# A change to a kernel

A Trainium2 kernel in Tile. Each change is traced through the code before it is run; then its result is given, and at the end why.

## The inputs

From the reference program:

~~~python
kernel_name = 'mk_adaln_d2_jaxref_r8_197e6f'
~~~

The reference program's inputs, by name, type and shape:

~~~text
L0_attn_x: float32 [16, 256, 128]
L0_attn_Wqkv: float32 [128, 384]
L0_attn_bqkv: float32 [384]
L0_attn_Wout: float32 [128, 128]
L0_attn_bout: float32 [128]
L0_attn_rel_emb: float32 [511, 8]
L0_ffn_router_w: float32 [128, 16]
L0_ffn_router_b: float32 [16]
L0_ffn_gate_up_proj: float32 [16, 128, 256]
L0_ffn_gate_up_bias: float32 [16, 256]
L0_ffn_down_proj: float32 [16, 128, 128]
L0_ffn_down_bias: float32 [16, 128]
L0_c: float32 [16, 128]
L0_wmod: float32 [128, 768]
L1_attn_Wk: float32 [128, 1024]
L1_attn_Wv: float32 [128, 1024]
L1_attn_Wo: float32 [1024, 128]
L1_attn_gate: float32 [16, 2]
L1_attn_freqs: float32 [16, 64]
L1_ffn_W_r: float32 [128, 128]
L1_ffn_W_k: float32 [128, 128]
L1_ffn_W_v: float32 [128, 128]
L1_ffn_mu_r: float32 [128]
L1_ffn_mu_k: float32 [128]
L1_c: float32 [16, 128]
L1_wmod: float32 [128, 768]
~~~

## The kernel

This version passes the check below. Parts that the changes do not touch are left out, as marked.

~~~python
import math
from contextlib import ExitStack
import concourse.bass as bass
import concourse.tile as tile
from concourse import mybir
from concourse.bass import ts
from concourse.masks import make_identity
from concourse._compat import with_exitstack
F32 = mybir.dt.float32
# ... lines 10 to 22 stand in the diff
GONE = -3.0e38
HD = 1024
NJ = HD // P
PHASE = 10.0
ROUND = 12582912.0
TWO_PI = 2.0 * math.pi
TWO_PI_IN = 6.283185
PI_IN = 3.1415925
TWO_PI_HI = 6.28125
TWO_PI_LO = TWO_PI - TWO_PI_HI
@with_exitstack
def tile_adaln_two_layers(ctx: ExitStack, tc: tile.TileContext, a: dict, out: bass.AP):
# ... lines 35 to 74 stand in the diff
        t = sp.tile(shape, F32, tag=name, name=name)
        nc.sync.dma_start(t, src)
        return t
    cT = [load_setup("cT0", [P, B], a["c0T"])]
    wmod = [load_setup("wmod0", [P, 6 * D], a["wmod0"])]
    cT.append(load_setup("cT1", [P, B], a["c1T"]))
    wmod.append(load_setup("wmod1", [P, 6 * D], a["wmod1"]))
    x = []
    for b in range(B):
        t = const.tile([P, NIT, D], F32, tag=f"x{b}", name=f"x{b}")
        x.append(t)
    def load_x(b):
# ... lines 87 to 113 stand in the diff
        nc.sync.dma_start(gates[i * 64 : (i + 1) * 64], by_parity[i].partition_broadcast(64))
    wr_now = load("wr_now", [P, D], a["WrT"])
    wk_now = load("wk_now", [P, D], a["WkT"])
    w_v = load("w_v", [P, D], a["WvT"])
    mu_r = load("mu_r", [P, 1], a["mu_r"])
    mu_k = load("mu_k", [P, 1], a["mu_k"])
    def gated(dst, src, tag):
        shape = list(dst.shape)
        sign = sp.tile(shape, F32, tag=f"{tag}_sign", name=f"{tag}_sign")
        nc.vector.tensor_scalar(sign, src, 0.0, 2.0, ALU.is_ge, ALU.mult)
        size = sp.tile(shape, F32, tag=f"{tag}_size", name=f"{tag}_size")
        nc.vector.scalar_tensor_tensor(size, sign, 1.0, src, ALU.subtract, ALU.mult)
        nc.vector.tensor_scalar(size, size, 0.25, None, ALU.max)
        nc.vector.scalar_tensor_tensor(dst, sign, 1.0, size, ALU.subtract, ALU.mult)
    mod, rows = [], []
    for n in range(2):
        sig = sp.tile([P, B], F32, tag=f"silu_sig{n}", name=f"silu_sig{n}")
        nc.scalar.activation(sig, cT[n], AF.Sigmoid)
        sc = sp.tile([P, B], F32, tag=f"silu{n}", name=f"silu{n}")
        nc.vector.tensor_mul(sc, cT[n], sig)
        pm = ps_m.tile([P, 6, B], F32, tag="m", name=f"pmod{n}")
        for k in range(6):
            nc.tensor.matmul(pm[:, k, :], wmod[n][:, ts(k, D)], sc, start=True, stop=True)
        m = const.tile([P, 6, B], F32, tag=f"mod{n}", name=f"mod{n}")
        nc.vector.tensor_copy(m, pm)
        for k in (1, 4):
            nc.vector.tensor_scalar(m[:, k, :], m[:, k, :], 1.0, None, ALU.add)
        mod.append(m)
        pg = ps_m.tile([B, 2, D], F32, tag="m", name=f"pgate{n}")
        for i, k in enumerate((2, 5)):
            nc.tensor.matmul(pg[:, i, :], sc, wmod[n][:, ts(k, D)], start=True, stop=True)
        g = const.tile([B, 2, D], F32, tag=f"gate_rows{n}", name=f"gate_rows{n}")
        gated(g, pg, f"gr{n}")
        rows.append(g)
    gaT1 = const.tile([P, B], F32, tag="gaT1", name="gaT1")
# ... lines 149 to 155 stand in the diff
            for q in range(4):
                pb = ps_s.tile([P, 4, D], F32, tag="s", name=f"p_{tag}_{q}")
                for k in range(4):
                    nc.tensor.matmul(pb[:, k, :], pick[:, 4 * q + k, :], rows[n][:, i, :], start=True, stop=True)
# ... lines 160 to 165 stand in the diff
        for i in range(NIT):
            nc.vector.bn_stats(stats[:, i, :], x[b][:, i, :])
            nc.vector.bn_aggr(mv[:, i, :], stats[:, i, :])
        rstd = small.tile([P, NIT], F32, tag="rstd", name=f"rstd_{tag}_{b}")
        nc.gpsimd.tensor_scalar(rstd, mv[:, :, 1], EPS, None, ALU.add)
        nc.gpsimd.tensor_tensor(rstd, rstd, neg_half, ALU.pow)
        hn = small.tile([P, NIT, D], F32, tag="hn", name=f"hn_{tag}_{b}")
        for i in range(NIT):
            nc.vector.tensor_scalar(
                hn[:, i, :], x[b][:, i, :], mv[:, i, 0:1], rstd[:, i : i + 1], ALU.subtract, ALU.mult
            )
        pt = ps_m.tile([P, NIT, P], F32, tag="m", name=f"pln_{tag}_{b}")
        for i in range(NIT):
            nc.tensor.transpose(pt[:, i, :], hn[:, i, :], ident)
        nc.scalar.activation(
            dst,
            pt.rearrange("p i t -> p (i t)"),
            AF.Identity,
            bias=mod[n][:, shift, b : b + 1],
            scale=mod[n][:, scale, b : b + 1],
# ... lines 186 to 191 stand in the diff
            lg = logit[c]
            shape = [P, 4, NE]
            def tl(nm):
                return small.tile(shape, F32, tag=f"rt_{nm}", name=f"rt_{nm}_{c}")
            def wide(t):
# ... lines 197 to 202 stand in the diff
                at = tl("at")
                nc.vector.tensor_tensor(at, left, wide(most), ALU.is_equal)
                nc.vector.tensor_tensor(at, at, ramp.unsqueeze(1).to_broadcast(shape), ALU.mult)
                first = small.tile([P, 4], F32, tag="rt_first", name=f"rt_first_{c}_{k}")
                nc.vector.tensor_reduce(first, at, AX.X, ALU.max)
                nc.vector.tensor_tensor(at, at, wide(first), ALU.is_equal)
# ... lines 209 to 214 stand in the diff
            nc.vector.tensor_tensor(e, lg, wide(top), ALU.subtract)
            nc.scalar.activation(e, e, AF.Exp)
            nc.vector.tensor_tensor(e, e, chosen, ALU.mult)
            total = small.tile([P, 4], F32, tag="rt_total", name=f"rt_total_{c}")
# ... lines 219 to 345 stand in the diff
                psc = ps_m.tile([NE, 4, P], F32, tag="m", name=f"psc_{c}")
                for i in range(4):
                    nc.tensor.transpose(psc[:, i, :], score[c][:, i, :], ident)
                scT = mp.tile([NE, 4, P], F32, tag="scT", name=f"scT_{c}")
                nc.vector.tensor_copy(scT, psc)
                pb = ps_m.tile([P, 4, D], F32, tag="m", name=f"pbias_{c}")
                for i in range(4):
                    nc.tensor.matmul(pb[:, i, :], scT[:, i, :], b_dn, start=True, stop=True)
                acc = mp.tile([P, 4, D], F32, tag="acc", name=f"acc_{c}")
                nc.vector.tensor_copy(acc, pb)
                h2 = hT2[c].rearrange("p k t -> p (k t)")
                prev = None
                def down(e, act):
                    pd = ps_t.tile([P, 4, D], F32, tag="t", name=f"pd_{c}_{e}")
                    for i in range(4):
                        nc.tensor.matmul(pd[:, i, :], act[:, ts(i, P)], w_dn[:, e, :], start=True, stop=True)
                    for i in range(4):
                        nc.vector.scalar_tensor_tensor(
                            acc[:, i, :], pd[:, i, :], score[c][:, i, e : e + 1], acc[:, i, :], ALU.mult, ALU.add
                        )
                for e in range(NE):
                    pg = ps_s.tile([P, 512], F32, tag="s", name=f"pg_{c}_{e}")
                    nc.tensor.matmul(pg, w_gu[:, e, 0 : 2 * D : 2], h2, start=True, stop=True)
                    pu = ps_s.tile([P, 512], F32, tag="s", name=f"pup_{c}_{e}")
                    nc.tensor.matmul(pu, w_gu[:, e, 1 : 2 * D : 2], h2, start=True, stop=True)
                    g = mp3.tile([P, 512], F32, tag="g", name=f"g_{c}_{e}")
                    nc.vector.tensor_scalar(g, pg, b_gu[:, 0, e : e + 1], LIMIT, ALU.add, ALU.min)
                    u = mp3.tile([P, 512], F32, tag="u", name=f"u_{c}_{e}")
                    nc.scalar.activation(u, pu, AF.Identity, bias=b_gu[:, 1, e : e + 1])
                    sg = mp3.tile([P, 512], F32, tag="sg", name=f"sg_{c}_{e}")
                    nc.scalar.activation(sg, g, AF.Sigmoid, scale=ALPHA)
                    nc.gpsimd.tensor_scalar(u, u, LIMIT, -LIMIT, ALU.min, ALU.max)
                    nc.gpsimd.tensor_tensor(sg, g, sg, ALU.mult)
                    act = mp3.tile([P, 512], F32, tag="act", name=f"act_{c}_{e}")
                    nc.vector.scalar_tensor_tensor(act, u, 1.0, sg, ALU.add, ALU.mult)
                    if prev is not None:
                        down(*prev)
                    prev = (e, act)
                down(*prev)
                for k in range(2):
                    b = 2 * c + k
                    part = acc[:, 2 * k : 2 * k + 2, :]
                    nc.gpsimd.tensor_tensor(
                        part, part, gb0[:, b, :].unsqueeze(1).to_broadcast([P, NIT, D]), ALU.mult
# ... lines 390 to 396 stand in the diff
    before = []
    for nm, w, mu in (("r", wr_now, mu_r), ("k", wk_now, mu_k)):
        rest = const.tile([P, 1], F32, tag=f"rest_{nm}", name=f"rest_{nm}")
        nc.vector.tensor_scalar(rest, mu, -1.0, 1.0, ALU.mult, ALU.add)
        t = const.tile([P, D], F32, tag=f"w{nm}_before", name=f"w{nm}_before")
        nc.vector.tensor_scalar(t, w, rest, None, ALU.mult)
# ... lines 403 to 409 stand in the diff
        for h in range(2):
            theta = sp.tile([P, 4, T], F32, tag="theta", name=f"theta{h}")
            for k in range(4):
                nc.vector.tensor_scalar(theta[:, k, :], times, freqs[:, 4 * h + k : 4 * h + k + 1], None, ALU.mult)
            turns = sp.tile([P, 4, T], F32, tag="turns", name=f"turns{h}")
            nc.vector.tensor_scalar(turns, theta, 1.0 / TWO_PI, ROUND, ALU.mult, ALU.add)
            nc.vector.tensor_scalar(turns, turns, ROUND, None, ALU.subtract)
            for part in (TWO_PI_HI, TWO_PI_LO):
                nc.vector.scalar_tensor_tensor(theta, turns, -part, theta, ALU.mult, ALU.add)
            nc.vector.tensor_scalar(theta, theta, PI_IN, -PI_IN, ALU.min, ALU.max)
            nc.scalar.activation(rotor[:, 4 * h : 4 * h + 4, 1, :], theta, AF.Sin)
            nc.scalar.activation(turns, theta, AF.Abs)
            nc.scalar.activation(rotor[:, 4 * h : 4 * h + 4, 0, :], turns, AF.Sin, bias=half_pi, scale=-1.0)
    with tc.tile_pool(name="holo", bufs=2) as hp, tc.tile_pool(name="holo1", bufs=1) as hp1:
        phasor = []
        for i in range(2):
            t = hp1.tile([P, 2, 2, T + 1], F32, tag=f"phasor{i}", name=f"phasor{i}")
            nc.gpsimd.memset(t[:, :, :, 0:1], 0.0)
            phasor.append(t)
        def tokens(c):
            hT = hp.tile([P, 2, T], F32, tag="hT3", name=f"hT3_{c}")
            for k in range(2):
                modulated(2 * c + k, 1, 0, 1, hT[:, k, :], "a1")
            return hT
# ... lines 434 to 436 left out
        def out_project(j, m_pos, m_assoc, po):
            for i, (w, m) in enumerate(((w_pos, m_pos), (w_assoc, m_assoc))):
                for k in range(2):
                    nc.tensor.matmul(
                        po,
# ... lines 442 to 444 left out
                        stop=(j == NJ - 1 and i == 1 and k == 1),
                    )
        def holo_end(c, po):
            o = hp.tile([P, 2, T], F32, tag="oT3", name=f"oT3_{c}")
            for k in range(2):
                b = 2 * c + k
                nc.scalar.activation(o[:, k, :], po[:, ts(k, T)], AF.Identity, scale=gaT1[:, b : b + 1])
            pt = ps_m.tile([P, 2, NIT, D], F32, tag="m", name=f"pho_{c}")
            for k in range(2):
                for i in range(NIT):
                    nc.tensor.transpose(pt[:, k, i, :], o[:, k, ts(i, P)], ident)
            for k in range(2):
                b = 2 * c + k
                for i in range(NIT):
                    nc.vector.scalar_tensor_tensor(
                        x[b][:, i, :], pt[:, k, i, :], inv_sqrt_t[:, i : i + 1], x[b][:, i, :], ALU.mult, ALU.add
                    )
        for c in range(NCH):
            hT = nxt.rearrange("p k t -> p (k t)")
            po = ps_t.tile([P, 2 * T], F32, tag="t", name=f"pout_{c}")
            for j in range(NJ):
                pk = ps_s.tile([P, 2 * T], F32, tag="s", name=f"pk1_{c}_{j}")
                nc.tensor.matmul(pk, w_k1[:, ts(j, P)], hT, start=True, stop=True)
                pv = ps_s.tile([P, 2 * T], F32, tag="s", name=f"pv1_{c}_{j}")
                nc.tensor.matmul(pv, w_v1[:, ts(j, P)], hT, start=True, stop=True)
                turn = hp.tile([P, 2, T], F32, tag="turn", name=f"turn_{c}_{j}")
# ... lines 471 to 487 left out
                ):
                    bound = hp.tile(both, F32, tag=f"bound_{nm}", name=f"bound_{nm}_{c}_{j}")
                    nc.gpsimd.tensor_tensor(bound, v2, bind, ALU.mult)
                    mem = hp.tile(both, F32, tag=f"mem_{nm}", name=f"mem_{nm}_{c}_{j}")
                    nc.vector.tensor_tensor_scan(
                        mem.rearrange("p s k t -> p (s k t)"),
                        keep.rearrange("p s t -> p (s t)"),
                        bound.rearrange("p s k t -> p (s k t)"),
                        0.0,
                        ALU.mult,
                        ALU.add,
                    )
                    nc.vector.tensor_tensor(mem, mem, probe, ALU.mult)
                    res.append(mem)
                if pend is not None:
                    out_project(*pend)
                    if pend[0] == NJ - 1:
                        holo_end(c - 1, pend[3])
                pend = (j, res[0], res[1], po)
# ... lines 507 to 510 left out
    with tc.tile_pool(name="mix", bufs=2) as xp, tc.tile_pool(name="mix1", bufs=1) as xp1:
        shifted = []
        for i in range(2):
            t = xp1.tile([P, 2, T + 1], F32, tag=f"shifted{i}", name=f"shifted{i}")
            nc.gpsimd.memset(t[:, :, 0:1], 0.0)
            shifted.append(t)
        for c in range(NCH):
            hz = shifted[c % 2]
            for k in range(2):
                modulated(2 * c + k, 1, 3, 4, hz[:, k, 1:], "f1")
            pk = ps_s.tile([P, 2, T], F32, tag="s", name=f"pk2_{c}")
            nc.tensor.matmul(pk, wk_now, hz[:, :, 1:], start=True, stop=False)
            nc.tensor.matmul(pk, wk_before, hz[:, :, 0:T], start=False, stop=True)
            pr = ps_t.tile([P, 2, NIT, D], F32, tag="t", name=f"pr2_{c}")
# ... lines 525 to 531 left out
            nc.scalar.activation(ka, pk, AF.Relu)
            nc.gpsimd.tensor_tensor(ka, ka, ka, ALU.mult)
            r = xp.tile([P, 2, NIT, D], F32, tag="r", name=f"r_{c}")
            nc.scalar.activation(r, pr, AF.Sigmoid)
            pv = ps_m.tile([P, 2, NIT, D], F32, tag="m", name=f"pv2_{c}")
            for k in range(2):
                for i in range(NIT):
                    nc.tensor.matmul(pv[:, k, i, :], ka[:, k, ts(i, P)], w_v, start=True, stop=True)
            y = xp.tile([P, 2, NIT, D], F32, tag="y2", name=f"y2_{c}")
            nc.vector.tensor_tensor(y, pv, r, ALU.mult)
            for k in range(2):
                b = 2 * c + k
                nc.gpsimd.tensor_tensor(
                    y[:, k], y[:, k], gb1[:, b, :].unsqueeze(1).to_broadcast([P, NIT, D]), ALU.mult
                )
                nc.vector.tensor_tensor(y[:, k], y[:, k], x[b], ALU.add)
                nc.sync.dma_start(out[b].rearrange("(i p) d -> p i d", p=P), y[:, k])
def _layout(inputs):
# ... lines 550 to 580 stand in the diff
        "wmod1": g["L1_wmod"],
        "freqs": g["L1_attn_freqs"].reshape(NJ, P).T,
        "gate_up": g["L0_ffn_gate_up_proj"],
        "gate_up_b": g["L0_ffn_gate_up_bias"].reshape(NE, D, 2).transpose(1, 2, 0),
        "down": g["L0_ffn_down_proj"],
        "down_b": g["L0_ffn_down_bias"],
        "Wk": g["L1_attn_Wk"],
        "Wv": g["L1_attn_Wv"],
        "Wo": g["L1_attn_Wo"],
        "gate": g["L1_attn_gate"],
        "WrT": g["L1_ffn_W_r"].T,
        "WkT": g["L1_ffn_W_k"].T,
        "WvT": g["L1_ffn_W_v"].T,
        "mu_r": g["L1_ffn_mu_r"][:, None],
        "mu_k": g["L1_ffn_mu_k"][:, None],
    }
    return {k: np.ascontiguousarray(v) for k, v in a.items()}
def kernel(**inputs):
    import concourse.bacc as _bacc
    import concourse.tile as _tile
    from concourse import mybir as _mybir
    from concourse.bass_utils import run_bass_kernel_spmd as _run
    nc = _bacc.Bacc("TRN2", target_bir_lowering=False, num_devices=1)
    arrays, args = {}, {}
    for name, v in _layout(inputs).items():
        arrays[f"in_{name}_dram"] = v
        args[name] = nc.dram_tensor(
            f"in_{name}_dram", v.shape, _mybir.dt.from_np(v.dtype), kind="ExternalInput"
        ).ap()
    out = nc.dram_tensor("out_0_dram", (B, T, D), F32, kind="ExternalOutput").ap()
# ... lines 611 to 614 left out
~~~

## The check

Each version is built for the chip and then run in the instruction-level simulator with its race detector on. The run must end, and the outputs must be finite and agree with the reference within bounds. A version can fail by a data race, a semaphore race, a deadlock, NaN or inf, wrong values, a read of memory that it has not written, or a refusal by the build. The simulator fills memory that was never written with NaN and refuses most reads of bytes that still belong to an earlier tile. Tile gives a tile its slot at its first write; tiles of one tag take their slots in the order in which the code first writes them, while other ready work may be reordered; a deadlock over slots is found when the kernel is built. The race detector takes semaphore waits and drains, with what follows from them, as order. Queue order serves between TensorE's matmuls and transposes, except in the row-tile case below; on another engine it does not order a compute instruction's write after an earlier compute instruction's read, whatever the distance. It also counts as data races, when nothing orders them, two engines on one PSUM bank and 32-partition quadrant, reads included; two matmuls from different row tiles of one tiling mode into one bank and quadrant; and two Pool instructions in which different Q7 cores both read or both write the same 16 partitions, the cores being counted from each operand's start partition. A wait on an engine's compute instruction covers its earlier compute instructions. Most reads of SBUF or PSUM bytes last written under another tensor's name are refused, padding included.

## Change 1, to the kernel above

~~~diff
--- before.py
+++ after.py
@@ -10,13 +10,17 @@
 AF = mybir.ActivationFunctionType
 ALU = mybir.AluOpType
 AX = mybir.AxisListType
+ENG = mybir.EngineType
+IN_ORDER = {ENG.PE, ENG.DVE, ENG.Activation, ENG.Pool}
 P = 128
 B, T, D = 16, 256, 128
 NIT = T // P
 NCH = B // 2
 EPS = 1e-5
 NH, DH = 16, 8
-NR = 4
+NU, NS = 2, 2
+NR = NU * NS
+ONES = 16
 QSCALE = 1.0 / math.sqrt(DH)
 NE, TOPK = 16, 4
 ALPHA, LIMIT = 1.702, 7.0
@@ -35,40 +39,29 @@
     nc = tc.nc
     const = ctx.enter_context(tc.tile_pool(name="const", bufs=1))
     small = ctx.enter_context(tc.tile_pool(name="small", bufs=4))
-    ps_s = ctx.enter_context(tc.tile_pool(name="ps_s", bufs=3, space=bass.MemoryType.PSUM))
-    ps_t = ctx.enter_context(tc.tile_pool(name="ps_t", bufs=2, space=bass.MemoryType.PSUM))
-    ps_m = ctx.enter_context(tc.tile_pool(name="ps_m", bufs=3, space=bass.MemoryType.PSUM))
+    def banks(stack):
+        return [
+            stack.enter_context(tc.tile_pool(name=nm, bufs=n, space=bass.MemoryType.PSUM))
+            for nm, n in (("ps_s", 3), ("ps_t", 2), ("ps_m", 3))
+        ]
+    first = ExitStack()
+    ps_s, ps_t, ps_m = banks(first)
     def load(name, shape, src):
         t = const.tile(shape, F32, tag=name, name=name)
         nc.sync.dma_start(t, src)
         return t
     ident = const.tile([P, P], F32, tag="ident", name="ident")
     make_identity(nc, ident)
-    neg_half = const.tile([P, NIT], F32, tag="neg_half", name="neg_half")
-    nc.gpsimd.memset(neg_half, -0.5)
+    neg_half4 = const.tile([P, 4], F32, tag="neg_half4", name="neg_half4")
+    nc.gpsimd.memset(neg_half4, -0.5)
+    neg_half = neg_half4[:, 0:NIT]
     half_pi = const.tile([P, 1], F32, tag="half_pi", name="half_pi")
     nc.gpsimd.memset(half_pi, math.pi / 2)
-    ones_row = const.tile([1, P], F32, tag="ones_row", name="ones_row")
-    nc.gpsimd.memset(ones_row, 1.0)
     ramp = const.tile([P, NE], F32, tag="ramp", name="ramp")
     nc.gpsimd.iota(ramp, [[-1, NE]], base=NE, channel_multiplier=0, allow_small_or_imprecise_dtypes=True)
     inv_sqrt_t = const.tile([P, NIT], F32, tag="inv_sqrt_t", name="inv_sqrt_t")
     nc.gpsimd.iota(inv_sqrt_t, [[P, NIT]], base=1, channel_multiplier=1, allow_small_or_imprecise_dtypes=True)
     nc.gpsimd.tensor_tensor(inv_sqrt_t, inv_sqrt_t, neg_half, ALU.pow)
-    keep = const.tile([P, 4, T], F32, tag="keep", name="keep")
-    nc.gpsimd.memset(keep, 1.0)
-    nc.gpsimd.memset(keep[:, :, 0:1], 0.0)
-    v_aug = []
-    for i in range(2):
-        t = const.tile([P, NIT, NH, 32], F32, tag=f"v_aug{i}", name=f"v_aug{i}")
-        nc.gpsimd.memset(t, 0.0)
-        nc.gpsimd.memset(t[:, :, :, DH : DH + 1], 1.0)
-        v_aug.append(t)
-    maxima = []
-    for i in range(3):
-        t = const.tile([P, NIT, P], F32, tag=f"maxima{i}", name=f"maxima{i}")
-        nc.gpsimd.memset(t, 0.0)
-        maxima.append(t)
     setup = tc.tile_pool(name="setup", bufs=1)
     sp = setup.__enter__()
     def load_setup(name, shape, src):
@@ -87,27 +80,21 @@
         nc.sync.dma_start(x[b], a["x"][b].rearrange("(i p) d -> p i d", p=P))
     load_x(0)
     load_x(1)
-    wq = load("wq", [P, NR, P], a["wq"])
-    wk = load("wk", [P, NR, P], a["wk"])
+    wq = load("wq", [P, NU, P], a["wq"])
+    wk = load("wk", [P, NU, P], a["wk"])
     wv = load("wv", [P, P], a["wv"])
     bq = load("bq", [P, NR], a["bq"])
-    bk = load("bk", [P, NR], a["bk"])
+    of_head = load("of_head", [P, NS], a["of_head"])
+    bk = load("bk", [P, NU], a["bk"])
     rel = load("rel", [P, T], a["rel"])
-    bv_bc = load("bv_bc", [P, D], a["bv"].partition_broadcast(P))
+    bv_col = load("bv_col", [P, 1], a["bv"])
     wout = load("wout", [P, D], a["wout"])
-    bout = load("bout", [1, D], a["bout"])
+    bout_bc = load("bout_bc", [P, D], a["bout"].partition_broadcast(P))
     wr = load("wr", [P, NE], a["router_w"])
     br_bc = load("br_bc", [P, NE], a["router_b"].partition_broadcast(P))
     for b in range(2, B):
         load_x(b)
     freqs = load("freqs", [P, NJ], a["freqs"])
-    w_gu = load("w_gu", [P, NE, 2 * D], a["gate_up"].rearrange("e h f -> h e f"))
-    b_gu = load("b_gu", [P, 2, NE], a["gate_up_b"])
-    w_dn = load("w_dn", [P, NE, D], a["down"].rearrange("e i h -> i e h"))
-    b_dn = load("b_dn", [NE, D], a["down_b"])
-    w_k1 = load("w_k1", [P, HD], a["Wk"])
-    w_v1 = load("w_v1", [P, HD], a["Wv"])
-    w_assoc = load("w_assoc", [P, NJ, D], a["Wo"].rearrange("(j p) f -> p j f", p=P))
     gates = const.tile([P, NJ, 2], F32, tag="gates", name="gates")
     by_parity = a["gate"].rearrange("(j two) c -> two j c", two=2)
     for i in range(2):
@@ -149,7 +136,7 @@
     gated(gaT1, mod[1][:, 2, :], "ga1")
     setup.__exit__(None, None, None)
     def spread(n, i, tag):
-        dst = const.tile([P, B, D], F32, tag=tag, name=tag)
+        dst = (const if i == 0 else late).tile([P, B, D], F32, tag=tag, name=tag)
         with tc.tile_pool(name=f"spread_{tag}", bufs=1) as pool:
             pick = pool.tile([B, B, P], F32, tag="pick", name=f"pick_{tag}")
             nc.vector.tensor_copy(pick, ident[0:B, 0:B].unsqueeze(2).to_broadcast([B, B, P]))
@@ -160,6 +147,7 @@
                 nc.any.tensor_copy(dst[:, 4 * q : 4 * q + 4, :], pb)
         return dst
     ga0 = spread(0, 0, "ga0")
+    first.close()
     def modulated(b, n, shift, scale, dst, tag):
         stats = small.tile([P, NIT, nc.vector.BN_STATS_DIM], F32, tag="stats", name=f"stats_{tag}_{b}")
         mv = small.tile([P, NIT, nc.vector.BN_AGGR_DIM], F32, tag="mv", name=f"mv_{tag}_{b}")
@@ -186,6 +174,14 @@
         )
     with tc.tile_pool(name="moe_in", bufs=1) as moe_in:
         hT2 = [moe_in.tile([P, 2, T], F32, tag=f"hT2_{c}", name=f"hT2_{c}") for c in range(NCH)]
+        def load_moe(name, shape, src):
+            t = moe_in.tile(shape, F32, tag=name, name=name)
+            nc.sync.dma_start(t, src)
+            return t
+        w_gu = load_moe("w_gu", [P, NE, 2 * D], a["gate_up"].rearrange("e h f -> h e f"))
+        b_gu = load_moe("b_gu", [P, 2, NE], a["gate_up_b"])
+        w_dn = load_moe("w_dn", [P, NE, D], a["down"].rearrange("e i h -> i e h"))
+        b_dn = load_moe("b_dn", [NE, D], a["down_b"])
         score = [moe_in.tile([P, 4, NE], F32, tag=f"score{c}", name=f"score{c}") for c in range(NCH)]
         logit = [moe_in.tile([P, 4, NE], F32, tag=f"logit{c}", name=f"logit{c}") for c in range(NCH)]
         def route(c):
@@ -197,6 +193,8 @@
                 return t.unsqueeze(2).to_broadcast(shape)
             left, top = lg, None
             for k in range(TOPK):
+                if k:
+                    yield "dve"
                 most = small.tile([P, 4], F32, tag=f"rt_most{min(k, 1)}", name=f"rt_most_{c}_{k}")
                 nc.vector.tensor_reduce(most, left, AX.X, ALU.max)
                 top = top if k else most
@@ -209,6 +207,7 @@
                 rest = tl("left")
                 nc.vector.scalar_tensor_tensor(rest, at, GONE, left, ALU.mult, ALU.add)
                 left = rest
+            yield "dve"
             chosen = tl("chosen")
             nc.vector.tensor_tensor(chosen, left, lg, ALU.not_equal)
             e = tl("exp")
@@ -219,127 +218,276 @@
             nc.vector.tensor_reduce(total, e, AX.X, ALU.add)
             nc.vector.reciprocal(total, total)
             nc.vector.tensor_tensor(score[c], e, wide(total), ALU.mult)
-        with tc.tile_pool(name="attn", bufs=2) as ap:
+        with ExitStack() as scope:
+            ap = scope.enter_context(tc.tile_pool(name="attn", bufs=2))
+            ap1 = scope.enter_context(tc.tile_pool(name="attn1", bufs=1))
+            p_s, p_st, p_m = (
+                scope.enter_context(tc.tile_pool(name=nm, bufs=n, space=bass.MemoryType.PSUM))
+                for nm, n in (("pa_s", 1), ("pa_st", 1), ("pa_m", 2))
+            )
+            scope.enter_context(tc.manual_schedule(engines=IN_ORDER))
+            v_aug = []
+            for i in range(2):
+                t = ap1.tile([P, 4, NH, 32], F32, tag=f"v_aug{i}", name=f"v_aug{i}")
+                nc.gpsimd.memset(t, 0.0)
+                nc.gpsimd.memset(t[:, :, :, DH : DH + 1], 1.0)
+                v_aug.append(t)
+            maxima = []
+            for i in range(3):
+                t = ap1.tile([P, NIT, P], F32, tag=f"maxima{i}", name=f"maxima{i}")
+                nc.gpsimd.memset(t, 0.0)
+                maxima.append(t)
+            def bank(shape, nm):
+                return p_m.tile(shape, F32, tag="m", name=nm)
+            pb = bank([P, D], "pbias")
+            nc.tensor.matmul(pb, bv_col.to_broadcast([P, P]), wout, start=True, stop=True)
+            bias = ap1.tile([P, D], F32, tag="bias", name="bias")
+            nc.vector.tensor_tensor(bias, pb, bout_bc, ALU.add)
+            ga_bias = ap1.tile([P, B, D], F32, tag="ga_bias", name="ga_bias")
+            nc.gpsimd.tensor_tensor(ga_bias, ga0, bias.unsqueeze(1).to_broadcast([P, B, D]), ALU.mult)
             qs, ks, outs = {}, {}, {}
-            def project(b):
-                hT = ap.tile([P, T], F32, tag="hT", name=f"hT_{b}")
-                modulated(b, 0, 0, 1, hT, "a0")
-                qx = ap.tile([P, NR, T], F32, tag="qx", name=f"qx_{b}")
-                kx = ap.tile([P, NR, T], F32, tag="kx", name=f"kx_{b}")
-                for r2 in range(NR // 2):
-                    pq = ps_m.tile([P, 2, T], F32, tag="m", name=f"pq_{b}_{r2}")
-                    pk = ps_m.tile([P, 2, T], F32, tag="m", name=f"pk_{b}_{r2}")
-                    for i in range(2):
-                        r = 2 * r2 + i
-                        nc.tensor.matmul(pq[:, i, :], wq[:, r, :], hT, start=True, stop=True)
-                        nc.scalar.activation(qx[:, r, :], pq[:, i, :], AF.Identity, bias=bq[:, r : r + 1])
-                    for i in range(2):
-                        r = 2 * r2 + i
-                        nc.tensor.matmul(pk[:, i, :], wk[:, r, :], hT, start=True, stop=True)
-                        nc.vector.scalar_tensor_tensor(
-                            kx[:, r, :], pk[:, i, :], bk[:, r : r + 1], rel, ALU.add, ALU.add
+            rounds = [(b, r) for b in range(B) for r in range(NR)]
+            def scores(n):
+                b, r = rounds[n]
+                c, k = divmod(b, 2)
+                s = p_s.tile([P, 4, NIT, T], F32, tag="s", name=f"s_{n}")
+                for i in range(NIT):
+                    for g in range(4):
+                        rows_ = slice(32 * g, 32 * g + 32)
+                        nc.tensor.matmul(
+                            s[:, g, i, :],
+                            qs[c][rows_, r, k, ts(i, P)],
+                            ks[c][rows_, r // NS, k, :],
+                            start=True,
+                            stop=True,
                         )
-                pv = ps_m.tile([P, NIT, D], F32, tag="m", name=f"pv_{b}")
-                for i in range(NIT):
-                    nc.tensor.matmul(pv[:, i, :], hT[:, ts(i, P)], wv, start=True, stop=True)
-                    nc.vector.tensor_tensor(
-                        v_aug[b % 2][:, i, :, 0:DH],
-                        pv[:, i, :].rearrange("p (h d) -> p h d", d=DH),
-                        bv_bc.rearrange("p (h d) -> p h d", d=DH),
-                        ALU.add,
-                    )
-                qs[b], ks[b] = qx, kx
-                outs[b] = ap.tile([P, NIT, NH, DH], F32, tag="heads", name=f"heads_{b}")
-            def row_maxima(b, r):
-                mx = maxima[(b * NR + r) % 3]
-                for g in range(4):
-                    rows_ = slice(32 * g, 32 * g + 32)
-                    s = ps_s.tile([P, NIT, T], F32, tag="s", name=f"s_{b}_{r}_{g}")
-                    for i in range(NIT):
+                return s
+            def row_maxima(n, s):
+                mx = maxima[n % 3]
+                nc.vector.tensor_reduce(
+                    mx.rearrange("p i (g x) -> p g i x", x=32)[:, :, :, ONES], s, AX.X, ALU.max, negate=True
+                )
+                return mx
+            def turned(n, mx):
+                b, r = rounds[n]
+                c, k = divmod(b, 2)
+                pm = bank([P, NIT, P], f"pmx_{n}")
+                for i in range(NIT):
+                    nc.tensor.transpose(pm[:, i, :], mx[:, i, :], ident)
+                q2 = ap.tile([P, T], F32, tag="q2", name=f"q2_{n}")
+                nc.vector.tensor_tensor(q2, qs[c][:, r, k, :], pm.rearrange("p i t -> p (i t)"), ALU.add)
+                return q2
+            def weights(n, q2, e, half):
+                b, r = rounds[n]
+                c, k = divmod(b, 2)
+                st = p_st.tile([P, 2, NIT, T], F32, tag="st", name=f"st_{n}_{half}")
+                for i in range(NIT):
+                    for g in range(2):
+                        h = 2 * half + g
+                        rows_ = slice(32 * h, 32 * h + 32)
                         nc.tensor.matmul(
-                            s[:, i, :], qs[b][rows_, r, ts(i, P)], ks[b][rows_, r, :], start=True, stop=True
+                            st[:, g, i, :],
+                            ks[c][rows_, r // NS, k, ts(i, P)],
+                            q2[rows_, :],
+                            start=True,
+                            stop=True,
                         )
-                    nc.vector.tensor_reduce(mx[:, :, 32 * g], s, AX.X, ALU.max, negate=True)
-                return mx
-            def weights(b, r, mx):
-                pm = ps_m.tile([P, NIT, P], F32, tag="m", name=f"pmx_{b}_{r}")
-                for i in range(NIT):
-                    nc.tensor.transpose(pm[:, i, :], mx[:, i, :], ident)
-                q2 = ap.tile([P, T], F32, tag="q2", name=f"q2_{b}_{r}")
-                nc.vector.tensor_tensor(q2, qs[b][:, r, :], pm.rearrange("p i t -> p (i t)"), ALU.add)
-                e = ap.tile([P, 4, NIT, T], F32, tag="exp", name=f"exp_{b}_{r}")
-                for g in range(4):
-                    rows_ = slice(32 * g, 32 * g + 32)
-                    st = ps_t.tile([P, NIT, T], F32, tag="t", name=f"st_{b}_{r}_{g}")
-                    for i in range(NIT):
-                        nc.tensor.matmul(
-                            st[:, i, :], ks[b][rows_, r, ts(i, P)], q2[rows_, :], start=True, stop=True
-                        )
-                    nc.scalar.activation(e[:, g, :, :], st, AF.Exp, scale=QSCALE)
-                return e
-            def values(b, r, e):
-                po = ps_m.tile([P, T], F32, tag="m", name=f"po_{b}_{r}")
+                nc.scalar.activation(e[:, 2 * half : 2 * half + 2, :, :], st, AF.Exp, scale=QSCALE)
+            def values(n, e):
+                b, r = rounds[n]
+                c, k = divmod(b, 2)
+                u, s = divmod(r, NS)
+                v_cols = v_aug[c % 2].rearrange("p i h x -> p i (h x)")
+                at = 256 * u + 16 * s
+                po = bank([P, T], f"po_{n}")
                 for i in range(NIT):
                     for g in range(4):
                         nc.tensor.matmul(
                             po[32 * g : 32 * g + 32, :],
-                            v_aug[b % 2][:, i, 4 * r + g, :],
+                            v_cols[:, 2 * k + i, at + 64 * g : at + 64 * g + 32],
                             e[:, g, i, :],
                             start=(i == 0),
                             stop=(i == NIT - 1),
                         )
-                o = ap.tile([P, T], F32, tag="o", name=f"o_{b}_{r}")
-                nc.scalar.copy(o, po)
-                pt = ps_m.tile([P, NIT, 4, 32], F32, tag="m", name=f"pot_{b}_{r}")
-                for i in range(NIT):
-                    nc.tensor.transpose(pt[:, i, :, :], o[:, ts(i, P)], ident)
-                inv = small.tile([P, NIT, 4], F32, tag="inv", name=f"inv_{b}_{r}")
-                nc.vector.reciprocal(inv, pt[:, :, :, DH])
+                if r == 0:
+                    outs[b] = ap.tile([P, NU, T], F32, tag="o", name=f"o_{b}")
+                o = outs[b][:, u, :]
+                if s == 0:
+                    nc.scalar.copy(o, po)
+                else:
+                    nc.vector.tensor_tensor(o, o, po, ALU.add)
+            def normalized(c, tag):
+                stats = small.tile([P, 4, nc.vector.BN_STATS_DIM], F32, tag="stats", name=f"stats_{tag}_{c}")
+                mv = small.tile([P, 4, nc.vector.BN_AGGR_DIM], F32, tag="mv", name=f"mv_{tag}_{c}")
+                rstd = small.tile([P, 4], F32, tag="rstd", name=f"rstd_{tag}_{c}")
+                hn = ap.tile([P, 4, D], F32, tag="hn4", name=f"hn_{tag}_{c}")
+                for k in range(2):
+                    for i in range(2 * k, 2 * k + 2):
+                        nc.vector.bn_stats(stats[:, i, :], x[2 * c + k][:, i % 2, :])
+                        nc.vector.bn_aggr(mv[:, i, :], stats[:, i, :])
+                    half = rstd[:, 2 * k : 2 * k + 2]
+                    nc.gpsimd.tensor_scalar(half, mv[:, 2 * k : 2 * k + 2, 1], EPS, None, ALU.add)
+                    nc.gpsimd.tensor_tensor(half, half, neg_half, ALU.pow)
+                    for i in range(2 * k, 2 * k + 2):
+                        nc.gpsimd.tensor_scalar(
+                            hn[:, i, :],
+                            x[2 * c + k][:, i % 2, :],
+                            mv[:, i, 0:1],
+                            rstd[:, i : i + 1],
+                            ALU.subtract,
+                            ALU.mult,
+                        )
+                    yield "dve"
+                return hn
+            def scaled(c, hn, shift, scale, dst, tag):
+                pt = bank([P, 4, P], f"pln_{tag}_{c}")
+                for i in range(4):
+                    nc.tensor.transpose(pt[:, i, :], hn[:, i, :], ident)
+                for k in range(2):
+                    b = 2 * c + k
+                    nc.scalar.activation(
+                        dst[:, k, :],
+                        pt[:, 2 * k : 2 * k + 2, :].rearrange("p i t -> p (i t)"),
+                        AF.Identity,
+                        bias=mod[0][:, shift, b : b + 1],
+                        scale=mod[0][:, scale, b : b + 1],
+                    )
+            def project(c):
+                hn = yield from normalized(c, "a0")
+                yield "mid"
+                hT = ap.tile([P, 2, T], F32, tag="hT", name=f"hT_{c}")
+                h2 = hT.rearrange("p k t -> p (k t)")
+                scaled(c, hn, 0, 1, hT, "a0")
+                qx = ap.tile([P, NR, 2, T], F32, tag="qx", name=f"qx_{c}")
+                kx = ap.tile([P, NU, 2, T], F32, tag="kx", name=f"kx_{c}")
+                for u in range(NU):
+                    yield "mid"
+                    pq = bank([P, 2, T], f"pq_{c}_{u}")
+                    nc.tensor.matmul(pq, wq[:, u, :], h2, start=True, stop=True)
+                    for s in range(NS):
+                        r = NS * u + s
+                        nc.scalar.activation(
+                            qx[:, r, :, :], pq, AF.Identity, bias=bq[:, r : r + 1], scale=of_head[:, s : s + 1]
+                        )
+                    yield "end"
+                    pk = bank([P, 2, T], f"pk_{c}_{u}")
+                    nc.tensor.matmul(pk, wk[:, u, :], h2, start=True, stop=True)
+                    yield "take"
+                    nc.vector.scalar_tensor_tensor(
+                        kx[:, u, :, :],
+                        pk,
+                        bk[:, u : u + 1],
+                        rel.unsqueeze(1).to_broadcast([P, 2, T]),
+                        ALU.add,
+                        ALU.add,
+                    )
+                yield "mid"
+                pv = bank([P, 4, D], f"pv_{c}")
+                for i in range(4):
+                    nc.tensor.matmul(pv[:, i, :], h2[:, ts(i, P)], wv, start=True, stop=True)
+                nc.scalar.copy(v_aug[c % 2][:, :, :, 0:DH], pv.rearrange("p i (h d) -> p i h d", d=DH))
+                qs[c], ks[c] = qx, kx
+            def attn_end(b):
+                o = outs.pop(b)
+                yield "end"
+                pt = bank([P, NIT, NU, P], f"pot_{b}")
+                for i in range(NIT):
+                    for u in range(NU):
+                        nc.tensor.transpose(pt[:, i, u, :], o[:, u, ts(i, P)], ident)
+                yield "take"
+                heads_ = pt.rearrange("p i u (h x) -> p i (u h) x", x=16)
+                inv = small.tile([P, NIT, NH], F32, tag="inv", name=f"inv_{b}")
+                nc.vector.reciprocal(inv, heads_[:, :, :, DH])
+                on = ap.tile([P, NIT, NH, DH], F32, tag="heads", name=f"heads_{b}")
                 nc.vector.tensor_tensor(
-                    outs[b][:, :, 4 * r : 4 * r + 4, :],
-                    pt[:, :, :, 0:DH],
-                    inv.unsqueeze(3).to_broadcast([P, NIT, 4, DH]),
-                    ALU.mult,
+                    on, heads_[:, :, :, 0:DH], inv.unsqueeze(3).to_broadcast([P, NIT, NH, DH]), ALU.mult
                 )
-            def attn_end(b):
-                pu = ps_m.tile([P, NIT, P], F32, tag="m", name=f"pu_{b}")
-                for i in range(NIT):
-                    nc.tensor.transpose(pu[:, i, :], outs[b][:, i, :, :].rearrange("p h d -> p (h d)"), ident)
+                yield "mid"
+                pu = bank([P, NIT, P], f"pu_{b}")
+                for i in range(NIT):
+                    nc.tensor.transpose(pu[:, i, :], on[:, i, :, :].rearrange("p h d -> p (h d)"), ident)
                 oT = ap.tile([P, NIT, P], F32, tag="oT", name=f"oT_{b}")
                 nc.scalar.copy(oT, pu)
-                py = ps_m.tile([P, NIT, D], F32, tag="m", name=f"py_{b}")
-                for i in range(NIT):
-                    nc.tensor.matmul(py[:, i, :], oT[:, i, :], wout, start=True, stop=False)
-                    nc.tensor.matmul(py[:, i, :], ones_row, bout, start=False, stop=True)
+                yield "end"
+                py = bank([P, NIT, D], f"py_{b}")
+                for i in range(NIT):
+                    nc.tensor.matmul(py[:, i, :], oT[:, i, :], wout, start=True, stop=True)
+                yield "take"
                 y = ap.tile([P, NIT, D], F32, tag="y", name=f"y_{b}")
-                nc.vector.tensor_tensor(y, py, ga0[:, b, :].unsqueeze(1).to_broadcast([P, NIT, D]), ALU.mult)
+                wide = [P, NIT, D]
+                nc.vector.tensor_tensor(y, py, ga0[:, b, :].unsqueeze(1).to_broadcast(wide), ALU.mult)
+                nc.gpsimd.tensor_tensor(x[b], x[b], ga_bias[:, b, :].unsqueeze(1).to_broadcast(wide), ALU.add)
                 nc.gpsimd.tensor_tensor(x[b], x[b], y, ALU.add)
-                c, k = divmod(b, 2)
-                modulated(b, 0, 3, 4, hT2[c][:, k, :], "f0")
-                pl = ps_m.tile([P, NIT, NE], F32, tag="m", name=f"pl_{b}")
-                for i in range(NIT):
-                    nc.tensor.matmul(pl[:, i, :], hT2[c][:, k, ts(i, P)], wr, start=True, stop=True)
-                nc.vector.tensor_tensor(
-                    logit[c][:, 2 * k : 2 * k + 2, :], pl, br_bc.unsqueeze(1).to_broadcast([P, NIT, NE]), ALU.add
-                )
-                if k:
-                    route(c)
-            rounds = [(b, r) for b in range(B) for r in range(NR)]
-            project(0)
+            def chunk_end(c):
+                yield from attn_end(2 * c + 1)
+                yield "dve"
+                hn = yield from normalized(c, "f0")
+                yield "mid"
+                scaled(c, hn, 3, 4, hT2[c], "f0")
+                yield "end"
+                pl = bank([P, 4, NE], f"pl_{c}")
+                h2 = hT2[c].rearrange("p k t -> p (k t)")
+                for i in range(4):
+                    nc.tensor.matmul(pl[:, i, :], h2[:, ts(i, P)], wr, start=True, stop=True)
+                yield "take"
+                nc.vector.tensor_tensor(logit[c], pl, br_bc.unsqueeze(1).to_broadcast([P, 4, NE]), ALU.add)
+                yield from route(c)
+            tasks = []
+            def start(steps, first=False):
+                t = [next(steps), steps]
+                tasks.insert(0, t) if first else tasks.append(t)
+            def take_step(place, all_of_them=False):
+                for t in list(tasks):
+                    if t[0] == place:
+                        t[0] = next(t[1], None)
+                        if t[0] is None:
+                            tasks.remove(t)
+                        if not all_of_them:
+                            return
+            start(project(0))
+            while tasks:
+                for place in ("dve", "mid", "end", "take"):
+                    take_step(place)
             mxs, es = {}, {}
             for n in range(len(rounds) + 2):
+                if n < len(rounds) and n % (2 * NR) == 0 and rounds[n][0] + 2 < B:
+                    start(project(rounds[n][0] // 2 + 1), first=True)
+                now = 1 <= n <= len(rounds)
+                if now:
+                    q2 = turned(n - 1, mxs.pop(n - 1))
                 if n < len(rounds):
-                    b, r = rounds[n]
-                    mxs[n] = row_maxima(b, r)
-                    if r == 2 and b + 1 < B:
-                        project(b + 1)
-                if 1 <= n <= len(rounds):
-                    es[n - 1] = weights(*rounds[n - 1], mxs.pop(n - 1))
+                    s = scores(n)
+                take_step("take", True)
+                take_step("dve")
+                if n < len(rounds):
+                    mxs[n] = row_maxima(n, s)
+                if now:
+                    es[n - 1] = ap.tile([P, 4, NIT, T], F32, tag="exp", name=f"exp_{n - 1}")
+                    weights(n - 1, q2, es[n - 1], 0)
                 if n >= 2:
-                    b, r = rounds[n - 2]
-                    values(b, r, es.pop(n - 2))
-                    if r == NR - 1:
-                        attn_end(b)
+                    values(n - 2, es.pop(n - 2))
+                take_step("mid")
+                if now:
+                    weights(n - 1, q2, es[n - 1], 1)
+                if n >= 2 and rounds[n - 2][1] == NR - 1:
+                    b = rounds[n - 2][0]
+                    start(chunk_end(b // 2) if b % 2 else attn_end(b))
+                take_step("end")
+            while tasks:
+                for place in ("take", "dve", "mid", "end"):
+                    take_step(place, place == "take")
+        ps_s, ps_t, ps_m = banks(ctx)
+        late = ctx.enter_context(tc.tile_pool(name="late", bufs=1, side="right"))
+        def load_late(name, shape, src):
+            t = late.tile(shape, F32, tag=name, name=name)
+            nc.sync.dma_start(t, src)
+            return t
+        w_k1 = load_late("w_k1", [P, HD], a["Wk"])
+        w_v1 = load_late("w_v1", [P, HD], a["Wv"])
+        w_assoc = load_late("w_assoc", [P, NJ, D], a["Wo"].rearrange("(j p) f -> p j f", p=P))
+        keep = late.tile([P, 4, T], F32, tag="keep", name="keep")
+        nc.gpsimd.memset(keep, 1.0)
+        nc.gpsimd.memset(keep[:, :, 0:1], 0.0)
         gb0 = spread(0, 1, "gb0")
         with tc.tile_pool(name="moe", bufs=2) as mp, tc.tile_pool(name="moe3", bufs=3) as mp3:
             for c in range(NCH):
@@ -390,7 +538,7 @@
                     )
                     nc.gpsimd.tensor_tensor(x[b], x[b], part, ALU.add)
     gb1 = spread(1, 1, "gb1")
-    w_pos = const.tile([P, NJ, D], F32, tag="w_pos", name="w_pos")
+    w_pos = late.tile([P, NJ, D], F32, tag="w_pos", name="w_pos")
     for j in range(NJ):
         nc.vector.tensor_scalar(w_pos[:, j, :], w_assoc[:, j, :], gates[:, j, 0:1], None, ALU.mult)
         nc.vector.tensor_scalar(w_assoc[:, j, :], w_assoc[:, j, :], gates[:, j, 1:2], None, ALU.mult)
@@ -403,7 +551,7 @@
         nc.vector.tensor_scalar(w, w, mu, None, ALU.mult)
         before.append(t)
     wr_before, wk_before = before
-    rotor = const.tile([P, NJ, 2, T], F32, tag="rotor", name="rotor")
+    rotor = late.tile([P, NJ, 2, T], F32, tag="rotor", name="rotor")
     with tc.tile_pool(name="phases", bufs=1) as sp:
         times = sp.tile([P, T], F32, tag="times", name="times")
         nc.gpsimd.iota(times, [[1, T]], base=0, channel_multiplier=0, allow_small_or_imprecise_dtypes=True)
@@ -550,31 +698,39 @@
     import numpy as np
     g = {k: np.asarray(v) for k, v in inputs.items()}
     f = np.float32
-    def padded_w(w):
-        o = np.zeros((D, NR, 4, 32), f)
-        o[:, :, :, 1 : 1 + DH] = w.reshape(D, NR, 4, DH)
-        return o.reshape(D, NR, P)
-    def padded_b(v, first):
-        o = np.zeros((NR, 4, 32), f)
-        o[:, :, 1 : 1 + DH] = v.reshape(NR, 4, DH)
-        o[:, :, 0] = first
-        return o.reshape(NR, P).T
+    def at_heads(v):
+        o = np.zeros(v.shape[:-1] + (NU, 4, 32), f)
+        v = v.reshape(v.shape[:-1] + (NU, NS, 4, DH))
+        for s in range(NS):
+            o[..., :, :, s * DH : (s + 1) * DH] = v[..., :, s, :, :]
+        return o
+    of_head = np.zeros((4, 32, NS), f)
+    for s in range(NS):
+        of_head[:, s * DH : (s + 1) * DH, s] = 1.0
+    def paired(v):
+        return v.reshape(v.shape[:-1] + (NU, NS, 4, DH)).swapaxes(-3, -2).reshape(v.shape)
     wqkv, bqkv = g["L0_attn_Wqkv"], g["L0_attn_bqkv"]
+    bq = at_heads(bqkv[:D])
+    bq = np.stack([np.where(of_head[None, :, :, s] > 0, bq, f(0)) for s in range(NS)], 1)
+    bk = at_heads(bqkv[D : 2 * D])
+    bk[..., ONES] = 1.0
     rel = np.zeros((4, 32, T), f)
-    rel[:, 1 : 1 + DH, 1:] = g["L0_attn_rel_emb"][: T - 1].T[None]
+    for s in range(NS):
+        rel[:, s * DH : (s + 1) * DH, 1:] = g["L0_attn_rel_emb"][: T - 1].T[None]
     a = {
         "c0T": g["L0_c"].T,
         "wmod0": g["L0_wmod"],
         "x": g["L0_attn_x"],
-        "wq": padded_w(wqkv[:, :D]),
-        "wk": padded_w(wqkv[:, D : 2 * D]),
-        "wv": wqkv[:, 2 * D :],
-        "bq": padded_b(bqkv[:D], 0.0),
-        "bk": padded_b(bqkv[D : 2 * D], 1.0),
+        "wq": at_heads(wqkv[:, :D]).reshape(D, NU, P),
+        "wk": at_heads(wqkv[:, D : 2 * D]).reshape(D, NU, P),
+        "wv": paired(wqkv[:, 2 * D :]),
+        "bq": bq.reshape(NR, P).T,
+        "bk": bk.reshape(NU, P).T,
+        "of_head": of_head.reshape(P, NS),
         "rel": rel.reshape(P, T),
-        "bv": bqkv[2 * D :],
-        "wout": g["L0_attn_Wout"],
-        "bout": g["L0_attn_bout"][None],
+        "bv": paired(bqkv[2 * D :])[:, None],
+        "wout": paired(g["L0_attn_Wout"].T).T,
+        "bout": g["L0_attn_bout"],
         "router_w": g["L0_ffn_router_w"],
         "router_b": g["L0_ffn_router_b"],
         "c1T": g["L1_c"].T,
~~~

### Trace

1. Hunks in diff order.
 - Constants: `NU, NS = 2, 2`, `ONES = 16`, `IN_ORDER`.
 - PSUM: the three pools move to `first`, closed after `ga0`, and are reopened by `banks(ctx)`.
 - Const: `neg_half` becomes a slice; `ones_row`, `keep`, `v_aug`, `maxima` leave const.
 - Loads: `wq`/`wk` `[P, NU, P]`, new `of_head`, `bv_col`, `bout_bc`; MoE weights go to `moe_in`, holo weights to `late`.
 - `spread` picks `const` or `late`; `route` becomes a generator.
 - Attention: rewritten as generators under `manual_schedule`, with pools `pa_s` 1, `pa_st` 1, `pa_m` 2.
 - Tail: `w_pos`, `rotor` in `late`; `_layout` repacks heads.

2. PSUM space. `s` is 4·2·256·4 = 8 KiB, four banks; `st` is 4 KiB, two banks; `m` is at most 2 KiB, two slots. The sum is 8 banks, and `first.close()` has freed the earlier pools. `banks(ctx)` comes after `scope` ends. Exactly full, never over.

3. Row tiles. Do two row tiles share a bank and quadrant? In `scores`, `s[:, g, i, :]` gives row tile g its own 2 KiB bank, in every round. In `weights`, bank 0 holds row tile 0 in half 0 and row tile 2 in half 1. But `pa_st` has one slot, so half 1's first write waits for half 0's `AF.Exp`, which itself waited for the matmuls. That semaphore chain separates them.

4. `values`: four column tiles write `po[32 * g : 32 * g + 32, :]`, K = 128, with `start=(i == 0)` per quadrant. The Trainium skill's PSUM page says a first matmul clears bits only in the bank and quadrants it writes, so the i = 1 matmuls accumulate correctly.

5. Head packing. `at_heads` puts original head 8u+4s+g at rows 32g+8s of group u. `paired` puts that head at position 8u+2g+s. With `at = 256u + 16s`, the slice starts in head 8u+2g. For s = 0, rows 0–7 hold values, row 8 the sum. For s = 1, 16 zero columns come first, then the next head at rows 16–23 and its sum at 24. Adding the two rounds leaves them disjoint, and `x=16` with column `DH` picks each sum. The largest end is 256+16+192+32 = 496 of 512. Head order 8u+2g+s matches `wout` and `bv`.

6. Maximum row. `kx` row 16 is 1 (bias), with `rel` filling rows 0–15 only; `qx` row 16 is 0 through `of_head` and `bq`. `maxima` is zero but for column 32g+16, so `q2` row 16 is −max. The other head's k rows meet zero q rows. Logits are those of the softmax as before.

7. Bias. `bv_col.to_broadcast([P, P])` as stationary gives bv·wout on every row; with `bout_bc` and `ga0` this is `ga_bias`. Softmax weights sum to 1, so adding it to x once equals the old form.

8. Does the in-order schedule deadlock on tag `m`, two slots? Order per trip: `turned`, [take], `values`, one mid, one end. The end tile (pk, pot, py or pl) is consumed at the next trip's `take_step("take", True)`, after `pm` but before `po`. Only one end tile is made per trip, so live tiles never exceed two. The start loop runs end then take for one task.

9. `exp`, two slots: trip n first-writes es[n−1] while es[n−2] awaits `values(n - 2)`; es[n−3] was used at trip n−1. `q2`, `s` and `st` are consumed before the next of their tag. `qx(c+1)` is first written at n = 8c+2, after `turned` for chunk c−1 ended at 8c; `kx` at 8c+3.

10. Is `qs[c]` ready? `project(1)` starts at n = 0: dve at 0 and 1, scaled at 1, pq0/pk0 at 2, pq1/pk1 at 3, pv at 4. Scores of chunk 1 begin at 8. `first=True` keeps this timing for every chunk.

11. Backlog. Per eight trips, mid needs 4+1+2 = 7 and end needs 2+2+3 = 7. dve needs 2 + 7 = 9, so route steps slip. Does `hn4` (two slots) then hold three? Running it: chunk_end(0) writes hn at 14, project(3) at 16 (freed 17), chunk_end(0) scaled at 21. chunk_end(3) writes at 46, project(7) at 48 (freed 49), chunk_end(3) waits at mid until 53, and chunk_end(4) takes dve at 51. Two are live then, since project(7)'s tile is freed. Slots come from a free pool, so chunk_end(4) need not wait for chunk_end(3)'s slot. chunk_end(4) is scaled at 54.

12. `o`, two slots: written at 4b+2, so pot(b) must come by trip 4b+9. The late case is b = 12: started at 53, ends at 53, 54, 55 go to pl(3), pl(4), py(11), pot(12) at 56; o(14) is written at 58. b = 13: pot at 58, o(15) at 62. It holds. In the tail the oldest task is served first, so hn of chunk 5 is scaled before chunk 7 could need a third slot.

13. `route` tags have four slots; two interleaved routes hold at most two of `rt_most0` and three of `rt_left`, as a step reads the old `left` while it writes `rest`. `mv` and `rstd` hold at most three.

14. Operands. `gpsimd.tensor_scalar` with `[P, 1]` mv and rstd touches SBUF only. `tensor_tensor(o, o, po)` and the `kx` instruction have one PSUM input each. `heads_` is a regular stride-16 view. Pool operands start at partition 0, so the cores do not cross. x is now read and later written on Pool; Tile tracks that WAR.

15. First reads. `v_aug` and `maxima` are memset in full before use; `keep` and the `late` weights are written under their new names; `late` exists before `spread(0, 1, "gb0")`, and i = 0 takes `const`. SBUF: const about 34 KiB, `moe_in` 44, attn 60, attn1 28, small about 10: near 176 of 208. The MoE phase with `late` (52) is similar.

16. No fault was found. The riskiest access is the Pool write of chunk_end(4)'s `hn4` at trip 51, closed by project(7)'s `scaled` at trip 49 freeing a slot. Residual risk lies in `manual_schedule` and `side="right"`, whose code is not printed. Forecast: it passes.

Verdict before the run: it passes the check (chance of passing: 80 in 100).

### Result

The version passed the check. It also gave the right result on a Trainium2 chip.

## Why change 1 passed

A near version deadlocked:

~~~text
DeadlockException: Deadlock detected!
Tile o_9_2514 (needed by I-2515, InstTensorCopy from kernel.py::311) is waiting for a slot of tag 'o' of pool 'attn' (bufs=2); all of that tag's slots are held by o_7_2051, o_8_2279.
If the tiles on a line above must be live at the same time, raise bufs= for their tag or give some of them another tag.
  line 759, in kernel: with _tile.TileContext(nc) as tc:
~~~

From that version to this one (the hunks that bear on the fault; 3 others are left out):

~~~diff
--- before.py
+++ after.py
@@ -297,4 +297,7 @@
                 b, r = rounds[n]
                 c, k = divmod(b, 2)
+                u, s = divmod(r, NS)
+                v_cols = v_aug[c % 2].rearrange("p i h x -> p i (h x)")
+                at = 256 * u + 16 * s
                 po = bank([P, T], f"po_{n}")
                 for i in range(NIT):
@@ -302,5 +305,5 @@
                         nc.tensor.matmul(
                             po[32 * g : 32 * g + 32, :],
-                            v_aug[c % 2][:, 2 * k + i, 4 * r + g, :],
+                            v_cols[:, 2 * k + i, at + 64 * g : at + 64 * g + 32],
                             e[:, g, i, :],
                             start=(i == 0),
@@ -308,6 +311,10 @@
                         )
                 if r == 0:
-                    outs[b] = ap.tile([P, NR, T], F32, tag="o", name=f"o_{b}")
-                nc.scalar.copy(outs[b][:, r, :], po)
+                    outs[b] = ap.tile([P, NU, T], F32, tag="o", name=f"o_{b}")
+                o = outs[b][:, u, :]
+                if s == 0:
+                    nc.scalar.copy(o, po)
+                else:
+                    nc.vector.tensor_tensor(o, o, po, ALU.add)
             def normalized(c, tag):
                 stats = small.tile([P, 4, nc.vector.BN_STATS_DIM], F32, tag="stats", name=f"stats_{tag}_{c}")
@@ -383,17 +390,17 @@
             def attn_end(b):
                 o = outs.pop(b)
+                yield "end"
+                pt = bank([P, NIT, NU, P], f"pot_{b}")
+                for i in range(NIT):
+                    for u in range(NU):
+                        nc.tensor.transpose(pt[:, i, u, :], o[:, u, ts(i, P)], ident)
+                yield "take"
+                heads_ = pt.rearrange("p i u (h x) -> p i (u h) x", x=16)
+                inv = small.tile([P, NIT, NH], F32, tag="inv", name=f"inv_{b}")
+                nc.vector.reciprocal(inv, heads_[:, :, :, DH])
                 on = ap.tile([P, NIT, NH, DH], F32, tag="heads", name=f"heads_{b}")
-                for i in range(NIT):
-                    yield "end"
-                    pt = bank([P, NR, P], f"pot_{b}_{i}")
-                    for r in range(NR):
-                        nc.tensor.transpose(pt[:, r, :], o[:, r, ts(i, P)], ident)
-                    yield "take"
-                    heads_ = pt.rearrange("p r (g x) -> p (r g) x", x=32)
-                    inv = small.tile([P, NH], F32, tag="inv", name=f"inv_{b}_{i}")
-                    nc.vector.reciprocal(inv, heads_[:, :, DH])
-                    nc.vector.tensor_tensor(
-                        on[:, i, :, :], heads_[:, :, 0:DH], inv.unsqueeze(2).to_broadcast([P, NH, DH]), ALU.mult
-                    )
+                nc.vector.tensor_tensor(
+                    on, heads_[:, :, :, 0:DH], inv.unsqueeze(3).to_broadcast([P, NIT, NH, DH]), ALU.mult
+                )
                 yield "mid"
                 pu = bank([P, NIT, P], f"pu_{b}")
@@ -412,5 +419,6 @@
                 nc.gpsimd.tensor_tensor(x[b], x[b], ga_bias[:, b, :].unsqueeze(1).to_broadcast(wide), ALU.add)
                 nc.gpsimd.tensor_tensor(x[b], x[b], y, ALU.add)
-            def to_experts(c):
+            def chunk_end(c):
+                yield from attn_end(2 * c + 1)
                 yield "dve"
                 hn = yield from normalized(c, "f0")
~~~

The tightest place is tag `o` of pool `attn`, two slots. `outs[b]` is first written in `values` at trip 4b+2, so the transposes that read the `o` tile of batch b-2 must already stand earlier in the engines' fixed order.

Here `attn_end` reads the whole `o` tile in one "end" step: `pt = bank([P, NIT, NU, P], f"pot_{b}")` is 2·2·128·4 = 2048 bytes, one bank. That fits because two heads share a 32-row group, summed by `nc.vector.tensor_tensor(o, o, po, ALU.add)`, so `o` has NU = 2 planes, not NR = 4.

In the near version `pt` was `[P, NR, P]` inside `for i in range(NIT)`, so each batch took two "end" steps for `pt` alone. With py, pk and pl, eight trips then need 2·3 + 2 + 1 = 9 "end" steps, and the loop offers eight. The backlog grows until `o_9`'s first write, an `InstTensorCopy`, is placed before the last reads of an older tile; the message names `o_7` and `o_8` as holders. Here the count is 2·2 + 2 + 1 = 7. `chunk_end` also runs an odd batch's `attn_end` before the expert steps. The rule, from the check's text and the message: a first write waits until a slot of its tag is released.

The trace in hindsight. Steps 11 and 12 decided it: 7 "end" steps per eight trips, and every `o` tile read before its slot is needed again.





Step 16 named `hn4` as riskiest; the near run points to `o`, which step 12 closed. It rested on unprinted `manual_schedule`; the result settles that doubt.

To carry over. When work is cut into steps placed in a fixed engine order, count the steps each period needs against the places offered, then check that the last reader of each tile is placed before the write that reuses its slot.
